# A change to a kernel

A Trainium2 kernel in Tile. Each change is traced through the code before it is run; then its result is given, and at the end why.

## The kernel

This version passes the check below.

~~~python
from contextlib import ExitStack
import concourse.bass as bass
import concourse.tile as tile
from concourse import mybir
from concourse.bass import ds, ts
from concourse.masks import make_causal_mask, make_identity
from concourse._compat import with_exitstack
F32 = mybir.dt.float32
I32 = mybir.dt.int32
AF = mybir.ActivationFunctionType
ALU = mybir.AluOpType
AX = mybir.AxisListType
ET = mybir.EngineType
PSUM = bass.MemoryType.PSUM
DRAM = bass.MemoryType.DRAM
P = 128
NEG = -1.0e30
BIG = 3.4e38
EPS = 1e-05
HD = 16
TOP_K = 6
NOWHERE = 1 << 20
GROUPS = (2, 4, 2)
SWAP = [(i + HD) % 32 for i in range(32)]
@with_exitstack
def attn_moe_postln_kernel(
    ctx: ExitStack,
    tc: tile.TileContext,
    x: bass.AP,
    w_qkv: bass.AP,
    w_out: bass.AP,
    gate_w: bass.AP,
    gate_b: bass.AP,
    w1: bass.AP,
    w3: bass.AP,
    w2: bass.AP,
    b1: bass.AP,
    b3: bass.AP,
    b2: bass.AP,
    out: bass.AP,
):
    nc = tc.nc
    B, S, D = x.shape
    NT = S // P
    ND = D // P
    E = gate_w.shape[1]
    EH = w1.shape[1] // (E + 2)
    HC = EH // 2
    HR = E * EH
    HS = 2 * EH
    WE = 2 * 2 * EH + 2 * D
    NH = (HR + HS + P - 1) // P
    NHS = NH - HR // P
    assert D == 2 * P and S == 512 and HR % P == 0 and sum(GROUPS) == B
    def rows(j):
        return min(P, HS - j * P)
    const = ctx.enter_context(tc.tile_pool(name="const", bufs=1))
    one = ctx.enter_context(tc.tile_pool(name="one", bufs=1))
    two = ctx.enter_context(tc.tile_pool(name="two", bufs=2))
    three = ctx.enter_context(tc.tile_pool(name="three", bufs=3))
    four = ctx.enter_context(tc.tile_pool(name="four", bufs=4))
    eight = ctx.enter_context(tc.tile_pool(name="eight", bufs=8))
    ten = ctx.enter_context(tc.tile_pool(name="ten", bufs=8))
    dram = ctx.enter_context(tc.tile_pool(name="dram", bufs=1, space=DRAM))
    ps_s = ctx.enter_context(tc.tile_pool(name="ps_s", bufs=4, space=PSUM))
    ps_o = ctx.enter_context(tc.tile_pool(name="ps_o", bufs=1, space=PSUM))
    ps = ctx.enter_context(tc.tile_pool(name="ps", bufs=3, space=PSUM))
    xts = {}
    def load_x(b):
        t = two.tile([P, NT, E + D], F32, tag="x", name=f"x_{b}")
        nc.sync.dma_start(out=t[:, :, E:], in_=x[b].rearrange("(t p) d -> p t d", p=P))
        xts[b] = t
    load_x(0)
    wqkv_sb = const.tile([P, ND, 3 * D], F32, name="wqkv_sb")
    nc.scalar.dma_start(out=wqkv_sb, in_=w_qkv.rearrange("(c p) n -> p c n", p=P))
    wout_sb = const.tile([P, ND, D], F32, name="wout_sb")
    nc.sync.dma_start(out=wout_sb, in_=w_out.rearrange("(c p) n -> p c n", p=P))
    gw_sb = const.tile([P, ND, E], F32, name="gw_sb")
    nc.sync.dma_start(out=gw_sb, in_=gate_w.rearrange("(c p) n -> p c n", p=P))
    gb_sb = const.tile([P, E], F32, name="gb_sb")
    nc.sync.dma_start(out=gb_sb, in_=gate_b.partition_broadcast(P))
    b1_sb = const.tile([P, NH], F32, name="b1_sb")
    nc.sync.dma_start(out=b1_sb, in_=b1)
    b3_sb = const.tile([P, NH], F32, name="b3_sb")
    nc.sync.dma_start(out=b3_sb, in_=b3)
    ws13_sb = const.tile([P, ND, 2 * HS], F32, name="ws13_sb")
    for i, w in enumerate((w1, w3)):
        nc.sync.dma_start(
            out=ws13_sb[:, :, ts(i, HS)], in_=w[:, HR:].rearrange("(c p) n -> p c n", p=P)
        )
    ws2_sb = const.tile([P, NHS, D], F32, name="ws2_sb")
    for j in range(NHS):
        r0 = HR + j * P
        nc.sync.dma_start(out=ws2_sb[: rows(j), j, :], in_=w2[r0 : r0 + rows(j), :])
    LAST = rows(NHS - 1)
    assert LAST < P and HC < P
    nc.sync.dma_start(out=ws2_sb[LAST : LAST + 1, NHS - 1, :], in_=b2[E : E + 1, :])
    load_x(1)
    we_sb = const.tile([P, E * WE], F32, name="we_sb")
    wev = we_sb.rearrange("p (e n) -> p e n", e=E)
    for c in range(ND):
        for i, w in enumerate((w1, w3)):
            nc.sync.dma_start(
                out=wev[:, :, (2 * c + i) * EH : (2 * c + i + 1) * EH],
                in_=w[ts(c, P), :HR].rearrange("p (e n) -> p e n", e=E),
            )
    for c in range(2):
        nc.sync.dma_start(
            out=wev[:HC, :, 4 * EH + c * D : 4 * EH + (c + 1) * D],
            in_=w2[:HR, :].rearrange("(e c p) d -> c p e d", c=2, p=HC)[c],
        )
    nc.sync.dma_start(
        out=wev[HC : HC + 1, :, 4 * EH + D :], in_=b2[:E, :].unsqueeze(0)
    )
    ident = const.tile([P, P], F32, name="ident")
    make_identity(nc, ident)
    none = const.tile([P, E + S], F32, name="none")
    mask = none[:, E:]
    nc.gpsimd.memset(mask[:, : S - P], 0.0)
    nc.vector.memset(none[:, :E].bitcast(I32), NOWHERE)
    make_causal_mask(nc, mask[:, S - P :], NEG)
    par = const.tile([P, 2], F32, name="par")
    nc.vector.tensor_reduce(
        par, ident.rearrange("p (g s i) -> p s g i", s=2, i=HD), AX.XY, ALU.add
    )
    lower = const.tile([P, E, E], F32, name="lower")
    nc.gpsimd.memset(lower, 1.0)
    nc.gpsimd.affine_select(
        out=lower,
        in_=lower,
        pattern=[[1, E], [-1, E]],
        compare_op=ALU.is_gt,
        fill=0.0,
        base=0,
        channel_multiplier=0,
    )
    ones = const.tile([P, P], F32, name="ones")
    nc.gpsimd.memset(ones, 1.0)
    before = const.tile([P, P], F32, name="before")
    nc.gpsimd.affine_select(
        out=before,
        in_=ones,
        pattern=[[1, P]],
        compare_op=ALU.is_gt,
        fill=0.0,
        base=0,
        channel_multiplier=-1,
    )
    kio = const.tile([P, TOP_K], F32, name="kio")
    nc.gpsimd.iota(
        kio, [[1, TOP_K]], base=0, channel_multiplier=0, allow_small_or_imprecise_dtypes=True
    )
    eio = const.tile([P, E], F32, name="eio")
    nc.gpsimd.iota(
        eio, [[1, E]], base=0, channel_multiplier=0, allow_small_or_imprecise_dtypes=True
    )
    pio = const.tile([P, 1], F32, name="pio")
    nc.gpsimd.iota(
        pio, [[0, 1]], base=0, channel_multiplier=1, allow_small_or_imprecise_dtypes=True
    )
    pio6 = const.tile([P, 1], F32, name="pio6")
    nc.gpsimd.iota(
        pio6, [[0, 1]], base=0, channel_multiplier=TOP_K, allow_small_or_imprecise_dtypes=True
    )
    tio = const.tile([P, NT * max(GROUPS)], F32, name="tio")
    nc.gpsimd.iota(
        tio,
        [[P, NT * max(GROUPS)]],
        base=0,
        channel_multiplier=0,
        allow_small_or_imprecise_dtypes=True,
    )
    nhalf = const.tile([P, 1], F32, name="nhalf")
    nc.gpsimd.memset(nhalf, -0.5)
    hbs1 = const.tile([P, NHS], F32, name="hbs1")
    nc.vector.tensor_scalar_mul(hbs1, b1_sb[:, HR // P :], 0.5)
    bs3_sb = b3_sb[:, HR // P :]
    v2 = const.tile([P, NT, 8, 3, HD], F32, name="v2")
    nc.gpsimd.memset(v2, 1.0)
    hTs = []
    for i in range(2):
        t = const.tile([P, 2, P], F32, tag=f"hT{i}", name=f"hT{i}")
        nc.gpsimd.memset(t, 1.0)
        hTs.append(t)
    sh_last = const.tile([P, S], F32, name="sh_last")
    nc.gpsimd.memset(sh_last, 1.0)
    flats = dram.tile([2, HR], F32, tag="flats", name="flats")
    shift = dram.tile([E, 2 * EH], F32, tag="shift", name="shift")
    def shifts():
        for i, b_sb in enumerate((b1_sb, b3_sb)):
            pt = ps.tile([HR // P, P], F32, tag="ps", name=f"bt_{i}")
            nc.tensor.transpose(pt, b_sb[:, : HR // P], ident)
            bt = two.tile([HR // P, P], F32, tag="xgT", name=f"bts_{i}")
            nc.vector.tensor_copy(bt, pt)
            nc.sync.dma_start(out=flats[i].rearrange("(j p) -> j p", p=P), in_=bt)
        lack = ten.tile([E, 2, EH], F32, tag="eT", name="lack")
        nc.sync.dma_start(out=lack, in_=flats.rearrange("i (e n) -> e i n", e=E))
        for c in range(ND):
            have = four.tile([E, 2, EH], F32, tag="yg", name=f"have_{c}")
            for i, w in enumerate((w1, w3)):
                nc.sync.dma_start(
                    out=have[:, i, :],
                    in_=w[(c + 1) * P - 1, :HR].rearrange("(e n) -> e n", e=E),
                )
            nc.vector.tensor_sub(lack, lack, have)
        nc.vector.tensor_scalar_mul(lack, lack, 0.5)
        nc.sync.dma_start(out=shift, in_=lack.rearrange("e i n -> e (i n)"))
    def shift_weights(e):
        c = four.tile([P, 2 * EH], F32, tag="yg", name=f"shift_{e}")
        nc.sync.dma_start(out=c, in_=shift[e].partition_broadcast(P))
        w = wev[:, e, : 4 * EH].rearrange("p (c n) -> p c n", c=ND)
        nc.vector.tensor_add(w, w, c.unsqueeze(1).to_broadcast([P, ND, 2 * EH]))
    def moments(xt, nm):
        st = four.tile([P, nc.vector.BN_STATS_DIM], F32, tag="st", name=f"st_{nm}")
        nc.vector.bn_stats(st, xt)
        mv = four.tile([P, nc.vector.BN_AGGR_DIM], F32, tag="mv", name=f"mv_{nm}")
        nc.vector.bn_aggr(mv, st)
        rstd = four.tile([P, 1], F32, tag="rstd", name=f"rstd_{nm}")
        nc.vector.tensor_scalar_add(mv[:, 1:2], mv[:, 1:2], EPS)
        nc.gpsimd.tensor_tensor(rstd, mv[:, 1:2], nhalf, ALU.pow)
        return mv, rstd
    def scale(xt, mv, rstd):
        nc.vector.tensor_scalar(xt, xt, mv[:, 0:1], rstd, ALU.subtract, ALU.mult)
    class Group:
        pass
    groups, group_of = [], {}
    for g, n in enumerate(GROUPS):
        o = Group()
        o.g = g
        o.batches = list(range(sum(GROUPS[:g]), sum(GROUPS[: g + 1])))
        o.cap = n * S + P
        o.tiles = n * S * TOP_K // P + E - 1
        assert o.tiles <= P
        o.xs = dram.tile([(E * o.cap) + E * P, E + D], F32, tag=f"xs{g}", name=f"xs_{g}")
        o.ys = dram.tile([n * S * TOP_K, D], F32, tag=f"ys{g}", name=f"ys_{g}")
        o.acc = dram.tile([n * S, D], F32, tag=f"acc{g}", name=f"acc_{g}")
        o.count = None
        o.scatters = []
        groups.append(o)
        for b in o.batches:
            group_of[b] = o
    x1Ts, kept = {}, {}
    clock = {"now": 0}
    due = {}
    def later(n, fn):
        due.setdefault(clock["now"] + n, ([], []))[n > 1].append(fn)
    vals = []
    for i in range(2):
        t = const.tile([P, 3, E], F32, tag=f"vals{i}", name=f"vals{i}")
        nc.gpsimd.tensor_copy(t[:, 1, :], eio)
        vals.append(t)
    def attention(b):
        grp = group_of[b]
        st = {}
        def transpose_x():
            xT = st["xT"] = one.tile([P, ND, S], F32, tag="xT", name=f"xT_{b}")
            for c in range(ND):
                tp = ps.tile([P, S], F32, tag="ps", name=f"xp_{b}_{c}")
                for t in range(NT):
                    nc.tensor.transpose(tp[:, ts(t, P)], xts[b][:, t, E + c * P : E + (c + 1) * P], ident)
                nc.scalar.copy(xT[:, c, :], tp)
        def project_qk(m):
            xT = st["xT"]
            if m == 0:
                st["qT"] = one.tile([P, ND, 2, S], F32, tag="qT", name=f"qT_{b}")
                st["kT"] = one.tile([P, ND, S], F32, tag="kT", name=f"kT_{b}")
            qT, kT = st["qT"], st["kT"]
            for w in range(2):
                pr = ps.tile([P, S], F32, tag="ps", name=f"qk_{b}_{m}_{w}")
                for c in range(ND):
                    nc.tensor.matmul(
                        pr,
                        lhsT=wqkv_sb[:, c, w * D + m * P : w * D + (m + 1) * P],
                        rhs=xT[:, c, :],
                        start=(c == 0),
                        stop=(c == ND - 1),
                    )
                if w == 0:
                    for i in range(2):
                        nc.vector.tensor_scalar_mul(qT[:, m, i, :], pr, par[:, i : i + 1])
                else:
                    nc.scalar.copy(kT[:, m, :], pr)
        def project_v():
            xT = st["xT"]
            for t in range(NT):
                pv = ps.tile([P, D], F32, tag="ps", name=f"v_{b}_{t}")
                for c in range(ND):
                    nc.tensor.matmul(
                        pv,
                        lhsT=xT[:, c, ts(t, P)],
                        rhs=wqkv_sb[:, c, 2 * D : 3 * D],
                        start=(c == 0),
                        stop=(c == ND - 1),
                    )
                (nc.scalar.copy if t % 2 else nc.vector.tensor_copy)(
                    v2[:, t, :, ::2, :], pv.rearrange("p (g s i) -> p g s i", s=2, i=HD)
                )
        def scores(q, m, s):
            n = (q + 1) * P
            qT, kT = st["qT"], st["kT"]
            es = []
            nb = four.tile([P, 4], F32, tag="nb", name=f"nb_{b}_{q}_{m}_{s}")
            scs = []
            for r in range(4):
                sc = ps_s.tile([P, S], F32, tag="sc", name=f"sc_{b}_{q}_{m}_{s}_{r}")
                nc.tensor.matmul(
                    sc[:, :n],
                    lhsT=qT[ts(r, 32), m, s, ts(q, P)],
                    rhs=kT[ts(r, 32), m, :n],
                    start=True,
                    stop=True,
                )
                scs.append(sc)
            for r in range(4):
                e = eight.tile([P, S], F32, tag="e", name=f"e_{b}_{q}_{m}_{s}_{r}")
                nc.vector.tensor_tensor_reduce(
                    out=e[:, :n],
                    in0=scs[r][:, :n],
                    in1=mask[:, S - n :],
                    scale=-0.25,
                    scalar=BIG,
                    op0=ALU.add,
                    op1=ALU.min,
                    accum_out=nb[:, r : r + 1],
                )
                nc.gpsimd.tensor_scalar(
                    e[:, :n], e[:, :n], -1.0, nb[:, r : r + 1], ALU.mult, ALU.add
                )
                es.append(e)
            return es
        def turn_weights(q, m, s, es):
            eTs = []
            for k in range(q + 1):
                tp = ps.tile([P, S], F32, tag="ps", name=f"tp_{b}_{q}_{m}_{s}_{k}")
                for r in range(4):
                    nc.tensor.transpose(tp[:, ts(r, P)], es[r][:, ts(k, P)], ident)
                eT = ten.tile([P, S], F32, tag="eT", name=f"eT_{b}_{q}_{m}_{s}_{k}")
                nc.scalar.activation(eT, tp, AF.Exp)
                eTs.append(eT)
            return eTs
        def weighted_v(q, m, s, eTs, po):
            for k in range(q + 1):
                for r in range(4):
                    nc.tensor.matmul(
                        po[ts(r, 32), m, s, :],
                        lhsT=v2[:, k, 4 * m + r, s : s + 2, :].rearrange("p h i -> p (h i)"),
                        rhs=eTs[k][:, ts(r, P)],
                        start=(k == 0),
                        stop=(k == q),
                    )
        def normalize(q, m, po, aT):
            nm = f"{b}_{q}_{m}"
            po = po[:, m]
            t = []
            for i in range(2):
                a = two.tile([P, P], F32, tag=f"t{i}", name=f"t{i}_{nm}")
                nc.scalar.mul(a, po[:, i, :], par[:, 1:2])
                t.append(a)
            later(1, lambda: divide(nm, m, po, t, aT))
        def divide(nm, m, po, t, aT):
            den = two.tile([P, P], F32, tag="den", name=f"den_{nm}")
            nc.vector.scalar_tensor_tensor(
                t[0], po[:, 1, :], par[:, 0:1], t[0], ALU.mult, ALU.add
            )
            nc.vector.stream_shuffle(den, t[0], SWAP)
            nc.vector.reciprocal(den, den)
            nc.vector.scalar_tensor_tensor(
                t[1], po[:, 0, :], par[:, 0:1], t[1], ALU.mult, ALU.add
            )
            nc.vector.tensor_mul(aT[:, m, :], t[1], den)
        def finish_tokens(t, aT):
            pr = ps.tile([P, D], F32, tag="ps", name=f"pr_{b}_{t}")
            for c in range(ND):
                nc.tensor.matmul(
                    pr,
                    lhsT=aT[:, c, :],
                    rhs=wout_sb[:, c, :],
                    start=(c == 0),
                    stop=(c == ND - 1),
                )
            xt = xts[b]
            nc.vector.tensor_add(xt[:, t, E:], pr, xt[:, t, E:])
            mv, rstd = moments(xt[:, t, E:], f"a_{b}_{t}")
            later(1, lambda: scale(xt[:, t, E:], mv, rstd))
        def transpose_tokens(t):
            tp = ps.tile([P, ND, P], F32, tag="ps", name=f"x1p_{b}_{t}")
            for c in range(ND):
                nc.tensor.transpose(tp[:, c, :], xts[b][:, t, E + c * P : E + (c + 1) * P], ident)
            if t == 0:
                x1Ts[b] = one.tile([P, ND, S], F32, tag="x1T", name=f"x1T_{b}")
            nc.scalar.copy(x1Ts[b][:, :, ts(t, P)], tp)
        def gate(t):
            pl = ps.tile([P, E], F32, tag="ps", name=f"pl_{b}_{t}")
            for c in range(ND):
                nc.tensor.matmul(
                    pl,
                    lhsT=x1Ts[b][:, c, ts(t, P)],
                    rhs=gw_sb[:, c, :],
                    start=(c == 0),
                    stop=(c == ND - 1),
                )
            nm = f"{b}_{t}"
            shp = [P, E]
            nmx = two.tile([P, 1], F32, tag="nmx", name=f"nmx_{nm}")
            nc.vector.tensor_reduce(nmx, pl, AX.X, ALU.max, negate=True)
            ex = two.tile(shp, F32, tag="ex", name=f"ex_{nm}")
            sm = two.tile([P, 1], F32, tag="sm", name=f"sm_{nm}")
            nc.scalar.activation(ex, pl, AF.Exp, bias=nmx[:, 0:1], accum_out=sm[:, 0:1])
            later(1, lambda: compare(t, ex, sm))
        def compare(t, ex, sm):
            nm = f"{b}_{t}"
            shp = [P, E]
            nc.vector.reciprocal(sm, sm)
            v = vals[t % 2]
            pb = v[:, 2, :]
            nc.vector.tensor_scalar_mul(pb, ex, sm[:, 0:1])
            bi = two.tile(shp, F32, tag="bi", name=f"bi_{nm}")
            nc.vector.tensor_add(bi, pb, gb_sb)
            shp2 = [P, E, E]
            bj = bi.unsqueeze(1).to_broadcast(shp2)
            bii = bi.unsqueeze(2).to_broadcast(shp2)
            gt = one.tile(shp2, F32, tag="ohc", name=f"gt_{nm}")
            eq = one.tile(shp2, F32, tag="all3", name=f"eq_{nm}")
            nc.vector.tensor_tensor(gt, bj, bii, ALU.is_gt)
            nc.vector.tensor_tensor(eq, bj, bii, ALU.is_equal)
            nc.gpsimd.tensor_mul(eq, eq, lower)
            nc.gpsimd.tensor_add(gt, gt, eq)
            later(1, lambda: choose(t, gt))
        def choose(t, gt):
            nm = f"{b}_{t}"
            shp = [P, E]
            rank = two.tile(shp, F32, tag="rank", name=f"rank_{nm}")
            nc.vector.tensor_reduce(rank, gt, AX.X, ALU.add)
            sel = two.tile(shp, F32, tag="sel", name=f"sel_{nm}")
            nc.vector.tensor_scalar(sel, rank, TOP_K - 0.5, None, ALU.is_lt)
            st["gate", t] = rank, sel
        def place(t):
            nm = f"{b}_{t}"
            rank, sel = st.pop(("gate", t))
            v = vals[t % 2]
            cnt = ps.tile([P, 2, E], F32, tag="ps", name=f"cnt_{nm}")
            for i, w in enumerate((before, ones)):
                nc.tensor.matmul(cnt[:, i, :], lhsT=w, rhs=sel, start=True, stop=True)
            run = four.tile([P, E], F32, tag="run", name=f"run_{nm}")
            if grp.count is None:
                nc.vector.tensor_copy(v[:, 0, :], cnt[:, 0, :])
                nc.vector.tensor_copy(run, cnt[:, 1, :])
            else:
                nc.vector.tensor_add(v[:, 0, :], cnt[:, 0, :], grp.count)
                nc.vector.tensor_add(run, cnt[:, 1, :], grp.count)
            grp.count = run
            first = ((b - grp.batches[0]) * S + t * P) * TOP_K
            nc.vector.tensor_scalar(
                xts[b][:, t, :E].bitcast(I32), rank, pio6[:, 0:1], float(first), ALU.add, ALU.add
            )
            oh = two.tile([P, TOP_K, E], F32, tag="oh", name=f"oh_{nm}")
            nc.vector.tensor_tensor(
                oh,
                rank.unsqueeze(1).to_broadcast([P, TOP_K, E]),
                kio.unsqueeze(2).to_broadcast([P, TOP_K, E]),
                ALU.is_equal,
            )
            shp3 = [P, TOP_K, 3, E]
            all3 = one.tile(shp3, F32, tag="all3", name=f"all3_{nm}")
            nc.gpsimd.tensor_mul(
                all3, oh.unsqueeze(2).to_broadcast(shp3), v.unsqueeze(1).to_broadcast(shp3)
            )
            later(1, lambda: keep(t, all3))
        def keep(t, all3):
            nm = f"{b}_{t}"
            kp = two.tile([P, 3, TOP_K], F32, tag="kp", name=f"kp_{nm}")
            nc.vector.tensor_reduce(kp.rearrange("p i k -> p k i"), all3, AX.X, ALU.add)
            if t == 0:
                kept[b] = eight.tile([P, NT, TOP_K], F32, tag="kept", name=f"kept_{b}")
            nc.vector.tensor_copy(kept[b][:, t], kp[:, 2])
            idi = two.tile([P, TOP_K], I32, tag="idi", name=f"idi_{nm}")
            nc.vector.scalar_tensor_tensor(
                idi, kp[:, 1], float(grp.cap), kp[:, 0], ALU.mult, ALU.add
            )
            st["idi", t] = idi
        def send(t, k0):
            idi = st["idi", t]
            for k in (k0, k0 + 1):
                d = nc.gpsimd.indirect_dma_start(
                    out=grp.xs,
                    out_offset=bass.IndirectOffsetOnAxis(ap=idi[:, k : k + 1], axis=0),
                    in_=xts[b][:, t, :],
                    in_offset=None,
                )
                key = f"scatter_{grp.g}"
                tc.declare_no_dep(
                    d.ins, group=key, reason="scatters of a group write disjoint slots"
                )
                tc.add_to_no_dep_group(key, d.ins)
        steps = [(q, m, s) for q in range(NT) for m in range(ND) for s in range(2)]
        done = {}
        def front(i):
            if i < len(steps):
                done[i] = scores(*steps[i])
        def back(i):
            add_up(i)
            if 1 <= i <= len(steps):
                done[i - 1] = turn_weights(*steps[i - 1], done[i - 1])
        def add_up(i):
            if not 0 <= i - 2 < len(steps):
                return
            q, m, s = steps[i - 2]
            if (m, s) == (0, 0):
                done["po"] = ps_o.tile([P, ND, 2, P], F32, tag="po", name=f"po_{b}_{q}")
                done["aT"] = one.tile([P, ND, P], F32, tag="aT", name=f"aT_{b}_{q}")
            weighted_v(q, m, s, done.pop(i - 2), done["po"])
            if s == 1:
                normalize(q, m, done["po"], done["aT"])
            if (m, s) == (ND - 1, 1):
                aT = done["aT"]
                later(2, lambda: finish_tokens(q, aT))
                later(4, lambda: transpose_tokens(q))
                later(5, lambda: gate(q))
                later(8, lambda: place(q))
                for i in range(3):
                    later(9 + i, lambda i=i: send(q, 2 * i))
        first = [transpose_x, lambda: project_qk(0), lambda: project_qk(1), project_v]
        units = [
            (lambda i=i: front(i), lambda i=i: back(i)) for i in range(len(steps) + 2)
        ]
        return first, units
    def shared_units(b):
        grp = group_of[b]
        hs = {}
        def hidden(j):
            n, x1T = rows(j), x1Ts[b]
            pa = ps.tile([P, S], F32, tag="ps", name=f"pa_{b}_{j}")
            pb = ps.tile([P, S], F32, tag="ps", name=f"pb_{b}_{j}")
            for i, acc in enumerate((pa, pb)):
                for c in range(ND):
                    nc.tensor.matmul(
                        acc[:n, :],
                        lhsT=ws13_sb[:, c, i * HS + j * P : i * HS + j * P + n],
                        rhs=x1T[:, c, :],
                        start=(c == 0),
                        stop=(c == ND - 1),
                    )
            ha = ten.tile([P, S], F32, tag="eT", name=f"sha_{b}_{j}")
            nc.scalar.activation(
                ha[:n, :], pa[:n, :], AF.Identity, bias=hbs1[:n, j : j + 1], scale=0.5
            )
            h = sh_last
            if j < NHS - 1:
                h = two.tile([P, S], F32, tag="sh", name=f"sh_{b}_{j}")
            nc.scalar.activation(h[:n, :], ha[:n, :], AF.Tanh)
            hb = ten.tile([P, S], F32, tag="eT", name=f"shb_{b}_{j}")
            nc.vector.scalar_tensor_tensor(
                hb[:n, :], pb[:n, :], bs3_sb[:n, j : j + 1], ha[:n, :], ALU.add, ALU.mult
            )
            hs[j] = h
            later(
                1,
                lambda: nc.vector.scalar_tensor_tensor(
                    h[:n, :], h[:n, :], 1.0, hb[:n, :], ALU.add, ALU.mult
                ),
            )
        def collect(t):
            py = ps.tile([P, D], F32, tag="ps", name=f"spy_{b}_{t}")
            for j in range(NHS):
                n = rows(j) + (j == NHS - 1)
                nc.tensor.matmul(
                    py,
                    lhsT=hs[j][:n, ts(t, P)],
                    rhs=ws2_sb[:n, j, :],
                    start=(j == 0),
                    stop=(j == NHS - 1),
                )
            z = xts[b][:, t, E:]
            nc.vector.tensor_add(z, py, z)
            at = (b - grp.batches[0]) * S + t * P
            nc.sync.dma_start(out=grp.acc[at : at + P, :], in_=z)
        units = [lambda j=j: hidden(j) for j in range(NHS)]
        units += [lambda t=t: collect(t) for t in range(NT)]
        return units
    why = "clamped on the chip, and a count of what it counts"
    def table(grp):
        g = grp.g
        nx = NT * len(grp.batches)
        shp = [P, E, nx]
        cmp = one.tile(shp, F32, tag="ohc", name=f"cmp_{g}")
        nc.vector.tensor_tensor(
            cmp,
            grp.count.unsqueeze(2).to_broadcast(shp),
            tio[:, :nx].unsqueeze(1).to_broadcast(shp),
            ALU.is_gt,
        )
        n = two.tile([P, E], F32, tag="ntile", name=f"ntile_{g}")
        nc.vector.tensor_reduce(n, cmp, AX.X, ALU.add)
        lo = one.tile([P, E, E], F32, tag="all3", name=f"lo_{g}")
        nc.vector.tensor_mul(lo, lower, n.unsqueeze(1).to_broadcast([P, E, E]))
        first = four.tile([P, E], F32, tag="first", name=f"first_{g}")
        grp.first = first
        nc.vector.tensor_reduce(first, lo, AX.X, ALU.add)
        past = two.tile([P, E], F32, tag="past", name=f"past_{g}")
        nc.vector.tensor_add(past, first, n)
        nc.vector.tensor_scalar(past, past, pio[:, 0:1], None, ALU.is_le)
        er = two.tile([P, 2], F32, tag="er", name=f"er_{g}")
        nc.vector.tensor_reduce(er[:, 0:1], past, AX.X, ALU.add)
        nc.vector.tensor_mul(past, past, n)
        i0 = two.tile([P, 1], F32, tag="i0", name=f"i0_{g}")
        nc.vector.tensor_reduce(i0, past, AX.X, ALU.add)
        nc.vector.tensor_sub(i0, pio, i0)
        nc.vector.tensor_scalar(i0, i0, float(P), None, ALU.mult)
        nc.vector.scalar_tensor_tensor(
            er[:, 1:2], er[:, 0:1], float(grp.cap), i0, ALU.mult, ALU.add
        )
        nc.vector.tensor_scalar(
            er[:, 1:2], er[:, 1:2], float(E * grp.cap + (E - 1) * P), None, ALU.min
        )
        nc.vector.tensor_scalar(er[:, 0:1], er[:, 0:1], float(E - 1), None, ALU.min)
        grp.er = er
        ends = two.tile([1, E], I32, tag="ends", name=f"ends_{g}")
        nc.vector.scalar_tensor_tensor(
            ends, eio[0:1, :], float(grp.cap), grp.count[0:1, :], ALU.mult, ALU.add
        )
        key = f"scatter_{g}"
        fills = []
        for i in range(0, E, 4):
            _, at = nc.values_load_multi_w_load_instructions(
                ends[0:1, i : i + 4],
                engines=[ET.SP],
                min_val=0,
                max_val=E * grp.cap,
                skip_runtime_bounds_check_because=why,
            )
            for r in at:
                fills.append(nc.sync.dma_start(out=grp.xs[ds(r, P), :], in_=none[:, : E + D]))
        fills.append(
            nc.sync.dma_start(
                out=grp.xs[E * grp.cap :, :].rearrange("(p n) d -> p n d", n=E),
                in_=none[:, : E + D].unsqueeze(1).to_broadcast([P, E, E + D]),
            )
        )
        for d in fills:
            tc.declare_no_dep(d.ins, group=key, reason="these slots are no token's")
            tc.add_to_no_dep_group(key, d.ins)
    def spread(grp):
        g = grp.g
        rows_ps = []
        for i in range(2):
            pt = ps.tile([1, P], F32, tag="ps", name=f"pt_{g}_{i}")
            nc.tensor.transpose(pt, grp.er[:, i : i + 1], ident)
            ti = two.tile([1, P], I32, tag=f"ti{i}", name=f"ti_{g}_{i}")
            nc.vector.tensor_copy(ti, pt)
            rows_ps.append(ti)
        grp.te, grp.tr = rows_ps
    def expert_units(grp):
        g = grp.g
        st = {"bank": 0}
        def bank(name, shape):
            st["bank"] += 1
            if g == len(groups) - 1 and st["bank"] % 2:
                return ps_s.tile(shape, F32, tag="sc", name=name)
            return ps.tile(shape, F32, tag="ps", name=name)
        def fetch(j):
            if j >= grp.tiles:
                return
            if j % 4 == 0:
                n = min(4, grp.tiles - j)
                _, st["e"] = nc.values_load_multi_w_load_instructions(
                    grp.te[0:1, j : j + n],
                    engines=[ET.PE, ET.SP],
                    min_val=0,
                    max_val=E - 1,
                    skip_runtime_bounds_check_because=why,
                )
                _, st["r"] = nc.values_load_multi_w_load_instructions(
                    grp.tr[0:1, j : j + n],
                    engines=[ET.SP],
                    min_val=0,
                    max_val=E * grp.cap + (E - 1) * P,
                    skip_runtime_bounds_check_because=why,
                )
            e, r = st["e"][j % 4], st["r"][j % 4]
            xg = three.tile([P, D], F32, tag="xg", name=f"xg_{g}_{j}")
            nc.sync.dma_start(out=xg, in_=grp.xs[ds(r, P), E:])
            at = eight.tile([P, 1], F32, tag="yat", name=f"yat_{g}_{j}")
            nc.sync.dma_start(out=at, in_=grp.xs[ds(r, P), ds(e, 1)])
            st["xg", j] = xg, e
            st["at", j] = at
        def turn(j):
            tp = bank(f"tb_{g}_{j}", [P, 4, P])
            if j + 1 < grp.tiles:
                xg = st["xg", j + 1][0]
                for c in range(ND):
                    nc.tensor.transpose(tp[:, c, :], xg[:, ts(c, P)], ident)
            if 0 <= j - 2:
                h, e = st["h", j - 2]
                for c in range(2):
                    nc.tensor.transpose(tp[:HC, 2 + c, :], h[:, ts(c, HC)], ident)
            if j + 1 < grp.tiles:
                xgT = two.tile([P, ND, P], F32, tag="xgT", name=f"xgT_{g}_{j}")
                nc.scalar.activation(
                    xgT, tp[:, :ND, :], AF.Identity, bias=ident[:, P - 1 :]
                )
                st["xgT", j + 1] = xgT
            if 0 <= j - 2:
                hT = hTs[j % 2]
                nc.scalar.copy(hT[:HC], tp[:HC, 2:, :])
                st["hT", j - 2] = hT
        def up(j):
            e = st["xg", j][1]
            xgT = st["xgT", j]
            pab = bank(f"pab_{g}_{j}", [P, 2 * EH])
            for c in range(ND):
                nc.tensor.matmul(
                    pab,
                    lhsT=xgT[:, c, :],
                    rhs=we_sb[:, ds(e * WE + c * 2 * EH, 2 * EH)],
                    start=(c == 0),
                    stop=(c == ND - 1),
                )
            h = three.tile([P, EH], F32, tag="h", name=f"h_{g}_{j}")
            nc.scalar.activation(h, pab[:, :EH], AF.Tanh, scale=0.5)
            nc.vector.scalar_tensor_tensor(h, h, 1.0, pab[:, :EH], ALU.add, ALU.mult)
            nc.vector.scalar_tensor_tensor(h, h, 0.5, pab[:, EH:], ALU.mult, ALU.mult)
            st["h", j] = h, e
        def down(j):
            if j < 0:
                return
            hT, e = st["hT", j], st["h", j][1]
            py = bank(f"py_{g}_{j}", [P, D])
            for c in range(2):
                nc.tensor.matmul(
                    py,
                    lhsT=hT[: HC + c, c, :],
                    rhs=we_sb[: HC + c, ds(e * WE + 4 * EH + c * D, D)],
                    start=(c == 0),
                    stop=(c == 1),
                )
            y = three.tile([P, D], F32, tag="y", name=f"y_{g}_{j}")
            nc.scalar.copy(y, py)
            d = nc.gpsimd.indirect_dma_start(
                out=grp.ys,
                out_offset=bass.IndirectOffsetOnAxis(ap=st["at", j].bitcast(I32), axis=0),
                in_=y,
                in_offset=None,
                bounds_check=len(grp.batches) * S * TOP_K - 1,
                oob_is_err=False,
            )
            key = f"rows_{g}"
            tc.declare_no_dep(d.ins, group=key, reason="a token's six rows are different rows")
            tc.add_to_no_dep_group(key, d.ins)
        def start():
            for j in range(3):
                fetch(j)
            turn(-1)
        units = [start]
        for j in range(grp.tiles + 2):
            def unit(j=j):
                fetch(j + 3)
                turn(j)
                if j < grp.tiles:
                    up(j)
                down(j - 2)
            units.append(unit)
        return units
    def combine_units(grp):
        tiles = [(b, t) for b in grp.batches for t in range(NT)]
        st = {}
        def load(i):
            if i >= len(tiles):
                return
            b, t = tiles[i]
            at = (b - grp.batches[0]) * S + t * P
            o = three.tile([P, D], F32, tag="o", name=f"o_{b}_{t}")
            nc.sync.dma_start(out=o, in_=grp.acc[at : at + P, :])
            yk = []
            for k in range(0, TOP_K, 2):
                pool, tag = (eight, "e") if grp.g else (four, "yg")
                y2 = pool.tile([P, 2, D], F32, tag=tag, name=f"yg_{b}_{t}_{k}")
                nc.sync.dma_start(
                    out=y2,
                    in_=grp.ys[at * TOP_K : (at + P) * TOP_K, :].rearrange(
                        "(p k) d -> p k d", k=TOP_K
                    )[:, k : k + 2, :],
                )
                yk += [y2[:, 0, :], y2[:, 1, :]]
            st[i] = o, yk
        def total(i):
            b, t = tiles[i]
            o, yk = st.pop(i)
            for k, y in enumerate(yk):
                nc.vector.scalar_tensor_tensor(
                    o, y, kept[b][:, t, k : k + 1], o, ALU.mult, ALU.add
                )
            st["last", i] = o, *moments(o, f"f_{b}_{t}")
        def leave(i):
            if i < 0:
                return
            b, t = tiles[i]
            o, mv, rstd = st.pop(("last", i))
            scale(o, mv, rstd)
            nc.sync.dma_start(out=out[b, ts(t, P), :], in_=o)
        units = [lambda: load(0)]
        for i in range(len(tiles)):
            units.append(lambda i=i: (load(i + 1), total(i), leave(i - 1)))
        units.append(lambda: leave(len(tiles) - 1))
        return units
    parts = [attention(b) for b in range(B)]
    line, sent = [], {}
    def nothing():
        pass
    def add(fn, behind=nothing):
        line.append((fn, behind))
    for fn in parts[0][0]:
        add(fn)
    rest = []
    for b in range(B):
        own = parts[b][1]
        for i, (fn, behind) in enumerate(own[:-2]):
            if i >= 5 and rest:
                add(lambda fn=fn, also=rest.pop(0): (fn(), also()), behind)
            else:
                add(fn, behind)
        nxt = parts[b + 1][0] if b + 1 < B else [nothing] * 4
        add(lambda a=own[-2][0], c=nxt[0]: (a(), c()), own[-2][1])
        add(lambda a=own[-1][0], c=nxt[1]: (a(), c()), own[-1][1])
        sent[b] = len(line) - 1 + 11
        add(nxt[2])
        add(nxt[3])
        rest = shared_units(b)
        if b + 2 < B:
            rest.append(lambda b=b: load_x(b + 2))
    for _ in range(10):
        add(nothing)
    for fn in rest:
        add(fn)
    LEAD = 7
    starts = [sent[g.batches[-1]] for g in groups]
    beside = {}
    def put(at, fn):
        beside.setdefault(min(at, len(line)), []).append(fn)
    put(10, shifts)
    for e in range(E):
        put(14 + e, lambda e=e: shift_weights(e))
    for g, grp in enumerate(groups):
        put(starts[g], lambda grp=grp: table(grp))
        put(starts[g] + 2, lambda grp=grp: spread(grp))
        units = expert_units(grp)
        put(starts[g] + 4, units[0])
        units = units[1:]
        if g >= 1:
            c = combine_units(groups[g - 1])
            k = max(1, len(units) // len(c))
            for i, u in enumerate(c):
                units.insert(min(len(units), 8 + i * (k + 1)), u)
        lo = starts[g] + LEAD
        hi = starts[g + 1] + LEAD if g + 1 < len(groups) else lo
        for i, u in enumerate(units):
            put(lo + (hi - lo) * i // len(units), u)
    with tc.manual_schedule(engines={ET.PE, ET.DVE, ET.Activation}):
        for i, (fn, behind) in enumerate(line):
            clock["now"] = i
            ends, then = due.pop(i, ([], []))
            for f in ends:
                f()
            fn()
            for f in then:
                f()
            for f in beside.pop(i, []):
                f()
            behind()
        for i in sorted(beside):
            for f in beside[i]:
                f()
        for fn in combine_units(groups[-1]):
            fn()
_INS = ["x", "w_qkv", "w_out", "gate_w", "gate_b", "w1", "w3", "w2", "b1", "b3", "b2"]
def kernel(**inputs):
    import numpy as np
    import concourse.bacc as bacc
    from concourse.bass_utils import run_bass_kernel_spmd
    f = {k[3:]: np.asarray(v) for k, v in inputs.items()}
    d = f["attn_x"].shape[-1]
    def units(routed, shared):
        return np.concatenate([routed.reshape(-1, d), shared]).T
    def columns(routed, shared):
        a = np.concatenate([routed.reshape(-1), shared])
        return np.pad(a, (0, -a.size % P)).reshape(-1, P).T
    given = {
        "x": f["attn_x"],
        "w_qkv": f["attn_w_qkv"],
        "w_out": f["attn_w_out"],
        "gate_w": f["ffn_gate_w"].T,
        "gate_b": f["ffn_gate_b"],
        "w1": units(f["ffn_w1"], f["ffn_ws1"]),
        "w3": units(f["ffn_w3"], f["ffn_ws3"]),
        "w2": np.concatenate(
            [f["ffn_w2"].transpose(0, 2, 1).reshape(-1, d), f["ffn_ws2"].T]
        ),
        "b1": columns(f["ffn_b1"], f["ffn_bs1"]),
        "b3": columns(f["ffn_b3"], f["ffn_bs3"]),
        "b2": np.concatenate([f["ffn_b2"], f["ffn_bs2"][None]]),
    }
    nc = bacc.Bacc("TRN2", target_bir_lowering=False, num_devices=1)
    arrays, args = {}, []
    for name in _INS:
        a = np.ascontiguousarray(given[name])
        arrays[f"in_{name}"] = a
        args.append(
            nc.dram_tensor(
                f"in_{name}", a.shape, mybir.dt.from_np(a.dtype), kind="ExternalInput"
            ).ap()
        )
    o = nc.dram_tensor("out_0", f["attn_x"].shape, F32, kind="ExternalOutput").ap()
    with tile.TileContext(nc) as tc:
        attn_moe_postln_kernel(tc, *args, o)
    r = run_bass_kernel_spmd(nc, [arrays], core_ids=[0])
    return r.results[0]["out_0"]
~~~

## The check

Each version is built for the chip and then run in the instruction-level simulator with its race detector on. The run must end, and the outputs must be finite and agree with the reference within bounds. A version can fail by a data race, a semaphore race, a deadlock, NaN or inf, wrong values, a read of memory that it has not written, or a refusal by the build. The simulator fills memory that was never written with NaN and refuses most reads of bytes that still belong to an earlier tile. Tile gives a tile its slot at its first write; tiles of one tag take their slots in the order in which the code first writes them, while other ready work may be reordered; a deadlock over slots is found when the kernel is built.

## Change 1, to the kernel above

~~~diff
--- before.py
+++ after.py
@@ -61,6 +61,7 @@
     four = ctx.enter_context(tc.tile_pool(name="four", bufs=4))
     eight = ctx.enter_context(tc.tile_pool(name="eight", bufs=8))
     ten = ctx.enter_context(tc.tile_pool(name="ten", bufs=8))
+    many = ctx.enter_context(tc.tile_pool(name="many", bufs=14))
     dram = ctx.enter_context(tc.tile_pool(name="dram", bufs=1, space=DRAM))
     ps_s = ctx.enter_context(tc.tile_pool(name="ps_s", bufs=4, space=PSUM))
     ps_o = ctx.enter_context(tc.tile_pool(name="ps_o", bufs=1, space=PSUM))
@@ -193,8 +194,11 @@
             bt = two.tile([HR // P, P], F32, tag="xgT", name=f"bts_{i}")
             nc.vector.tensor_copy(bt, pt)
             nc.sync.dma_start(out=flats[i].rearrange("(j p) -> j p", p=P), in_=bt)
+        later(6, load_shifts)
+    def load_shifts():
         lack = ten.tile([E, 2, EH], F32, tag="eT", name="lack")
         nc.sync.dma_start(out=lack, in_=flats.rearrange("i (e n) -> e i n", e=E))
+        haves = []
         for c in range(ND):
             have = four.tile([E, 2, EH], F32, tag="yg", name=f"have_{c}")
             for i, w in enumerate((w1, w3)):
@@ -202,14 +206,19 @@
                     out=have[:, i, :],
                     in_=w[(c + 1) * P - 1, :HR].rearrange("(e n) -> e n", e=E),
                 )
-            nc.vector.tensor_sub(lack, lack, have)
-        nc.vector.tensor_scalar_mul(lack, lack, 0.5)
-        nc.sync.dma_start(out=shift, in_=lack.rearrange("e i n -> e (i n)"))
+            haves.append(have)
+        def end_shifts():
+            for have in haves:
+                nc.vector.tensor_sub(lack, lack, have)
+            nc.vector.tensor_scalar_mul(lack, lack, 0.5)
+            nc.sync.dma_start(out=shift, in_=lack.rearrange("e i n -> e (i n)"))
+        later(6, end_shifts)
     def shift_weights(e):
         c = four.tile([P, 2 * EH], F32, tag="yg", name=f"shift_{e}")
         nc.sync.dma_start(out=c, in_=shift[e].partition_broadcast(P))
         w = wev[:, e, : 4 * EH].rearrange("p (c n) -> p c n", c=ND)
-        nc.vector.tensor_add(w, w, c.unsqueeze(1).to_broadcast([P, ND, 2 * EH]))
+        c = c.unsqueeze(1).to_broadcast([P, ND, 2 * EH])
+        later(2, lambda: nc.vector.tensor_add(w, w, c))
     def moments(xt, nm):
         st = four.tile([P, nc.vector.BN_STATS_DIM], F32, tag="st", name=f"st_{nm}")
         nc.vector.bn_stats(st, xt)
@@ -217,7 +226,8 @@
         nc.vector.bn_aggr(mv, st)
         rstd = four.tile([P, 1], F32, tag="rstd", name=f"rstd_{nm}")
         nc.vector.tensor_scalar_add(mv[:, 1:2], mv[:, 1:2], EPS)
-        nc.gpsimd.tensor_tensor(rstd, mv[:, 1:2], nhalf, ALU.pow)
+        with tc.high_priority(offset=300):
+            nc.gpsimd.tensor_tensor(rstd, mv[:, 1:2], nhalf, ALU.pow)
         return mv, rstd
     def scale(xt, mv, rstd):
         nc.vector.tensor_scalar(xt, xt, mv[:, 0:1], rstd, ALU.subtract, ALU.mult)
@@ -243,7 +253,7 @@
     clock = {"now": 0}
     due = {}
     def later(n, fn):
-        due.setdefault(clock["now"] + n, ([], []))[n > 1].append(fn)
+        due.setdefault(clock["now"] + n, ([], []))[n > 2].append(fn)
     vals = []
     for i in range(2):
         t = const.tile([P, 3, E], F32, tag=f"vals{i}", name=f"vals{i}")
@@ -277,7 +287,7 @@
                     )
                 if w == 0:
                     for i in range(2):
-                        nc.vector.tensor_scalar_mul(qT[:, m, i, :], pr, par[:, i : i + 1])
+                        nc.scalar.mul(qT[:, m, i, :], pr, par[:, i : i + 1])
                 else:
                     nc.scalar.copy(kT[:, m, :], pr)
         def project_v():
@@ -420,12 +430,13 @@
             bj = bi.unsqueeze(1).to_broadcast(shp2)
             bii = bi.unsqueeze(2).to_broadcast(shp2)
             gt = one.tile(shp2, F32, tag="ohc", name=f"gt_{nm}")
-            eq = one.tile(shp2, F32, tag="all3", name=f"eq_{nm}")
+            eq = one.tile(shp2, F32, tag="eq", name=f"eq_{nm}")
             nc.vector.tensor_tensor(gt, bj, bii, ALU.is_gt)
             nc.vector.tensor_tensor(eq, bj, bii, ALU.is_equal)
-            nc.gpsimd.tensor_mul(eq, eq, lower)
-            nc.gpsimd.tensor_add(gt, gt, eq)
-            later(1, lambda: choose(t, gt))
+            with tc.high_priority(offset=300):
+                nc.gpsimd.tensor_mul(eq, eq, lower)
+                nc.gpsimd.tensor_add(gt, gt, eq)
+            later(2, lambda: choose(t, gt))
         def choose(t, gt):
             nm = f"{b}_{t}"
             shp = [P, E]
@@ -462,10 +473,11 @@
             )
             shp3 = [P, TOP_K, 3, E]
             all3 = one.tile(shp3, F32, tag="all3", name=f"all3_{nm}")
-            nc.gpsimd.tensor_mul(
-                all3, oh.unsqueeze(2).to_broadcast(shp3), v.unsqueeze(1).to_broadcast(shp3)
-            )
-            later(1, lambda: keep(t, all3))
+            with tc.high_priority(offset=300):
+                nc.gpsimd.tensor_mul(
+                    all3, oh.unsqueeze(2).to_broadcast(shp3), v.unsqueeze(1).to_broadcast(shp3)
+                )
+            later(2, lambda: keep(t, all3))
         def keep(t, all3):
             nm = f"{b}_{t}"
             kp = two.tile([P, 3, TOP_K], F32, tag="kp", name=f"kp_{nm}")
@@ -513,12 +525,12 @@
                 normalize(q, m, done["po"], done["aT"])
             if (m, s) == (ND - 1, 1):
                 aT = done["aT"]
-                later(2, lambda: finish_tokens(q, aT))
-                later(4, lambda: transpose_tokens(q))
-                later(5, lambda: gate(q))
-                later(8, lambda: place(q))
+                later(3, lambda: finish_tokens(q, aT))
+                later(5, lambda: transpose_tokens(q))
+                later(6, lambda: gate(q))
+                later(10, lambda: place(q))
                 for i in range(3):
-                    later(9 + i, lambda i=i: send(q, 2 * i))
+                    later(13 + i, lambda i=i: send(q, 2 * i))
         first = [transpose_x, lambda: project_qk(0), lambda: project_qk(1), project_v]
         units = [
             (lambda i=i: front(i), lambda i=i: back(i)) for i in range(len(steps) + 2)
@@ -582,7 +594,7 @@
         g = grp.g
         nx = NT * len(grp.batches)
         shp = [P, E, nx]
-        cmp = one.tile(shp, F32, tag="ohc", name=f"cmp_{g}")
+        cmp = two.tile(shp, F32, tag="xgT", name=f"cmp_{g}")
         nc.vector.tensor_tensor(
             cmp,
             grp.count.unsqueeze(2).to_broadcast(shp),
@@ -591,7 +603,7 @@
         )
         n = two.tile([P, E], F32, tag="ntile", name=f"ntile_{g}")
         nc.vector.tensor_reduce(n, cmp, AX.X, ALU.add)
-        lo = one.tile([P, E, E], F32, tag="all3", name=f"lo_{g}")
+        lo = two.tile([P, E, E], F32, tag="xgT", name=f"lo_{g}")
         nc.vector.tensor_mul(lo, lower, n.unsqueeze(1).to_broadcast([P, E, E]))
         first = four.tile([P, E], F32, tag="first", name=f"first_{g}")
         grp.first = first
@@ -677,9 +689,10 @@
                     skip_runtime_bounds_check_because=why,
                 )
             e, r = st["e"][j % 4], st["r"][j % 4]
-            xg = three.tile([P, D], F32, tag="xg", name=f"xg_{g}_{j}")
+            pool, tag = (eight, "e") if g == len(groups) - 1 else (three, "xg")
+            xg = pool.tile([P, D], F32, tag=tag, name=f"xg_{g}_{j}")
             nc.sync.dma_start(out=xg, in_=grp.xs[ds(r, P), E:])
-            at = eight.tile([P, 1], F32, tag="yat", name=f"yat_{g}_{j}")
+            at = many.tile([P, 1], F32, tag="yat", name=f"yat_{g}_{j}")
             nc.sync.dma_start(out=at, in_=grp.xs[ds(r, P), ds(e, 1)])
             st["xg", j] = xg, e
             st["at", j] = at
@@ -746,14 +759,15 @@
             key = f"rows_{g}"
             tc.declare_no_dep(d.ins, group=key, reason="a token's six rows are different rows")
             tc.add_to_no_dep_group(key, d.ins)
+        ahead = 6 if g == len(groups) - 1 else 3
         def start():
-            for j in range(3):
+            for j in range(ahead):
                 fetch(j)
             turn(-1)
         units = [start]
         for j in range(grp.tiles + 2):
             def unit(j=j):
-                fetch(j + 3)
+                fetch(j + ahead)
                 turn(j)
                 if j < grp.tiles:
                     up(j)
@@ -768,11 +782,14 @@
                 return
             b, t = tiles[i]
             at = (b - grp.batches[0]) * S + t * P
-            o = three.tile([P, D], F32, tag="o", name=f"o_{b}_{t}")
+            pool, tag = (four, "yg") if grp.g else (three, "o")
+            o = pool.tile([P, D], F32, tag=tag, name=f"o_{b}_{t}")
             nc.sync.dma_start(out=o, in_=grp.acc[at : at + P, :])
             yk = []
             for k in range(0, TOP_K, 2):
-                pool, tag = (eight, "e") if grp.g else (four, "yg")
+                pool, tag = (ten, "eT") if grp.g else (four, "yg")
+                if grp is groups[-1] and i % 2:
+                    pool, tag = eight, "e"
                 y2 = pool.tile([P, 2, D], F32, tag=tag, name=f"yg_{b}_{t}_{k}")
                 nc.sync.dma_start(
                     out=y2,
@@ -797,9 +814,10 @@
             o, mv, rstd = st.pop(("last", i))
             scale(o, mv, rstd)
             nc.sync.dma_start(out=out[b, ts(t, P), :], in_=o)
-        units = [lambda: load(0)]
+        ahead = 2 if grp is groups[-1] else 1
+        units = [lambda: [load(i) for i in range(ahead)]]
         for i in range(len(tiles)):
-            units.append(lambda i=i: (load(i + 1), total(i), leave(i - 1)))
+            units.append(lambda i=i: (load(i + ahead), total(i), leave(i - 1)))
         units.append(lambda: leave(len(tiles) - 1))
         return units
     parts = [attention(b) for b in range(B)]
@@ -814,20 +832,20 @@
     for b in range(B):
         own = parts[b][1]
         for i, (fn, behind) in enumerate(own[:-2]):
-            if i >= 5 and rest:
+            if i >= 7 and rest:
                 add(lambda fn=fn, also=rest.pop(0): (fn(), also()), behind)
             else:
                 add(fn, behind)
         nxt = parts[b + 1][0] if b + 1 < B else [nothing] * 4
         add(lambda a=own[-2][0], c=nxt[0]: (a(), c()), own[-2][1])
         add(lambda a=own[-1][0], c=nxt[1]: (a(), c()), own[-1][1])
-        sent[b] = len(line) - 1 + 11
+        sent[b] = len(line) - 1 + 15
         add(nxt[2])
         add(nxt[3])
         rest = shared_units(b)
         if b + 2 < B:
             rest.append(lambda b=b: load_x(b + 2))
-    for _ in range(10):
+    for _ in range(14):
         add(nothing)
     for fn in rest:
         add(fn)
@@ -836,9 +854,9 @@
     beside = {}
     def put(at, fn):
         beside.setdefault(min(at, len(line)), []).append(fn)
-    put(10, shifts)
+    put(6, shifts)
     for e in range(E):
-        put(14 + e, lambda e=e: shift_weights(e))
+        put(22 + e, lambda e=e: shift_weights(e))
     for g, grp in enumerate(groups):
         put(starts[g], lambda grp=grp: table(grp))
         put(starts[g] + 2, lambda grp=grp: spread(grp))
~~~

### Trace

1. Hunks in order.
 - New pool `many` (14 slots) for `yat`.
 - `shifts` split into `shifts`, `load_shifts`, `end_shifts`; touches `eT` (`lack`), `yg` (`have`), DRAM `flats` and `shift`.
 - `shift_weights` adds through `later(2, ...)`; tag `yg`.
 - `rstd`, the `eq`/`gt` pair and `all3` on Pool get raised priority.
 - `later` puts n = 2 in the early list (`[n > 2]`).
 - `qT` written by ScalarE from PSUM `pr`.
 - `eq` gets its own tag; `choose` and `keep` at +2.
 - Token chain at +3, +5, +6, +10, +13..15.
 - `cmp` and `lo` move to `xgT` (2 slots).
 - Last group's `xg` moves to `e` (8 slots), six ahead.
 - Combine: `o` to `yg`, `y2` to `eT` or `e`, last group two ahead.
 - Shared units start at unit 7; `sent` +15; 14 idle entries; shift puts at 6 and 22+e.

2. Line positions. Batch b has base 4 + 20b, and unit i sits at base + i. `sent[0]` = 22 - 1 + 15 = 36, `starts` = 56, 136, 176. The last step of tile q is added up at unit u = 4q + 5.

3. Shifts. `shifts` at 6, `load_shifts` at 12, `end_shifts` at 18, first `shift_weights` at 22. The DRAM `flats` and `shift` are written before they are read in code order. Adds run at 24 + e, the last at 39 for E = 16 (E is not printed); the first expert work is at 60. At 24 the early list adds tile 0 before load 2, so in code order at most 2 of 4 `yg` slots are held. `later` is defined below these functions but is called only at run time. Closed.

4. Does `lack`, held from 12 to 18, starve `eT`? Eight slots come from a free pool, so seven remain. `add_up(i)` consumes a step's up to 4 tiles before `turn_weights` writes the next up to 4, and the release is by earlier PE matmuls. A strict rotation would block here, but slots are taken from those free. Closed.

5. Token chain at u: finish +3 (late list), scale +4, transpose +5, gate +6, compare +7, choose +9, place +10, keep +12 (early), sends +13, +14, +15. `st["gate", t]` is set at +9 and popped at +10; `idi` is set at +12 and used from +13. The next tile's keep is at +16, with two `idi` slots. `gt`, `eq` and `all3` are one-slot tags, reused four units later: `gt` +7 to +9 against +11, `all3` +10 to +12 against +14. `vals[t % 2]` is rewritten at +15, after the +10 read. Closed.

6. `aT` has one slot. `aT` of q is read by `finish_tokens` at 4q + 8, late list. `aT` of q+1 is first written by `divide` for m = 0: `normalize` at 4q + 7, then `later(1)` gives 4q + 8, early list. So the write precedes the old tile's last read in code order. Is that a deadlock?
 - DVE stops at `tensor_mul(aT[:, m, :], ...)` until the PE matmuls of `finish_tokens(q)` end.
 - PE before them in entry 4q + 8: the four score matmuls, whose `sc` slots were freed by DVE reads of unit 4q + 7, ahead of the stop.
 - At unit 8, `hidden(1)` takes `pa` and `pb`. `pb` is freed only by DVE after the stop, yet `pr` takes the third `ps` slot; the `tp` tiles before were freed by ScalarE.
 - At unit 12 a `collect` holds one `ps` tile; at unit 16 `transpose_x` has tiles freed by ScalarE.
 - For q = 3 the next batch writes `aT` at base + 24, after finish at base + 20.
 PE never needs DVE past the stop, so the cycle does not close. It costs a stall only.

7. Does a single per-engine order allow such a forward wait? The manual order names engines, and the release depends on all accessors. With E = 16 the passing code already has this: start of group 2 leaves its `xgT` held while group 1's ScalarE write of the next `xgT` waits for the `up` that PE reaches later. That supports it, as far as E = 16 holds.

8. Can `collect` change rows before `send` reads them? Last send of t = 3 is at base + 17 + 15 = base + 32, late list. `collect(3)` is at base + 20 + 7 + NHS + 3 = base + 30 + NHS. With NHS = 2 that is 32 in `fn`, before the late list, and wrong rows would be sent. With NHS = 3 it is 33. EH is not printed. `sh` has two slots holding NHS - 1 tiles until `collect`, so NHS is at most 3 and fits 3 exactly. The size stays the one unseen fact; 3 is the natural reading.

9. Does `rest` fit? Units 7 to 15 give 9 places; rest is NHS + 5 = 8. A leftover would be lost at `rest = shared_units(b)`, but HC < P bounds NHS at 4, so even 9 fits. `load_x(b+2)` lands at unit 14, before `transpose_x` at 16. `x1T` of the next batch is first written at unit 10, after `hidden(2)` at unit 9. Closed.

10. `table` in `xgT`. At 136 and 176 one `xgT` tile waits for a later `up`. `cmp` takes the other slot, is freed by its reduce, and `lo` takes it. With E = 16 and nx = 16 each is 256 floats, equal to the tag's 1 KiB. Closed.

11. Last group's fetch. Attention ended near 161, and start is at 180. At unit j the live `xg` are j+1..j+6, six of eight `e` slots. `yat` with E = 16: at 180 group 1 still holds about 105..109, plus six new makes 11; fetch 110 makes 12, within 14. Alone, j-2..j+6 is 9. PE keeps a few more expert indices in registers; the limit is not printed, and the growth is one block of four.

12. Combine. Group 1: `o` live i-1, i, i+1, 3 of 4 `yg`; `y2` 6 of 8 `eT`, after `hidden` is over in code. Group 2: `o` i-1..i+2, exactly 4 of 4; even i uses `eT`, 6 of 8; odd i uses `e`, 6 of 8, with every `xg` already read. `leave(i-1)` frees one before the next load. Group 0 is unchanged. Closed.

13. Operands. `nc.scalar.mul` reads fp32 PSUM and writes SBUF with a [P,1] scale, as `normalize` does; the Trainium skill on ScalarE permits both. Pool work under raised priority touches SBUF only, and `rstd` and `all3` keep their first-write order. Dependencies still come from accesses. Space grows by about 1 KiB for `eq` plus small `yat` slots.

14. End of line. Length is 162 + 2 + 14 + 7 = 185; the last sends are at 176, group 2's units at 183, and nothing due is left unpopped. `table(2)` at 176 follows the sends as it is in the `beside` list.

15. Weighing. No certain fault was found. The riskiest new access is the early write of the next `aT` in step 6, closed by the third `ps` slot for `pr` and by PE's freedom from later DVE work. Next is the one-entry margin of step 8. The forecast is a pass.

Verdict before the run: it passes the check (chance of passing: 82 in 100).

### Result

The version passed the check. It also gave the right result on a Trainium2 chip.

## Why change 1 passed

A near version deadlocked:

~~~text
DeadlockException: Deadlock detected!
Tile x_2_2289 (needed by I-2290, InstDMACopy from kernel.py::72) is waiting for a slot of tag 'x' of pool 'two' (bufs=2); all of that tag's slots are held by x_0_90, x_1_112.
Tile shift_4_1435 (needed by I-1436, InstDMACopy from kernel.py::218) is waiting for a slot of tag 'yg' of pool 'four' (bufs=4); all of that tag's slots are held by shift_0_1266, shift_1_1309, shift_2_1360, shift_3_1390.
Tile eq_0_1_1120 (needed by I-1122, InstTensorTensor from kernel.py::435) is waiting for a slot of tag 'all3' of pool 'one' (bufs=1); all of that tag's slots are held by all3_0_0_1057.
[cut]
~~~

From that version to this one:

~~~diff
--- before.py
+++ after.py
@@ -431,5 +431,5 @@
             bii = bi.unsqueeze(2).to_broadcast(shp2)
             gt = one.tile(shp2, F32, tag="ohc", name=f"gt_{nm}")
-            eq = one.tile(shp2, F32, tag="all3", name=f"eq_{nm}")
+            eq = one.tile(shp2, F32, tag="eq", name=f"eq_{nm}")
             nc.vector.tensor_tensor(gt, bj, bii, ALU.is_gt)
             nc.vector.tensor_tensor(eq, bj, bii, ALU.is_equal)
@@ -595,5 +595,5 @@
         nx = NT * len(grp.batches)
         shp = [P, E, nx]
-        cmp = one.tile(shp, F32, tag="ohc", name=f"cmp_{g}")
+        cmp = two.tile(shp, F32, tag="xgT", name=f"cmp_{g}")
         nc.vector.tensor_tensor(
             cmp,
@@ -604,5 +604,5 @@
         n = two.tile([P, E], F32, tag="ntile", name=f"ntile_{g}")
         nc.vector.tensor_reduce(n, cmp, AX.X, ALU.add)
-        lo = one.tile([P, E, E], F32, tag="all3", name=f"lo_{g}")
+        lo = two.tile([P, E, E], F32, tag="xgT", name=f"lo_{g}")
         nc.vector.tensor_mul(lo, lower, n.unsqueeze(1).to_broadcast([P, E, E]))
         first = four.tile([P, E], F32, tag="first", name=f"first_{g}")
~~~

The weakest place is a one-slot tag shared by two tiles, `all3`, first written by Pool, and `eq`, first written by DVE. `place` writes `all3` at +10 from a token tile's last `add_up`, and DVE frees it in `keep` at +12. The next tile's `compare` writes `eq` at +11.

With `eq` still in tag `all3`, that DVE write waits for a reduce that stands later in DVE's manual order, so the slot is never freed. The message names exactly this: `eq_0_1_1120` waits and `all3_0_0_1057` holds the slot. The `x` and `yg` waits likely follow from the stopped DVE. `tag="eq"` cuts the cycle. In the kernel before the change, `place` was at +8, `keep` at +9 and the next `compare` at +10.

Moving `cmp` prevents a second cycle of the same kind. `gt` for batch 2, tile 0 is written at entry 56 and read by `choose` at 58, while `table` of group 0 runs at 56, after it. A `cmp` in one-slot `ohc` would wait for `choose` behind it on DVE (not run separately). Before, `table` ran ahead of that `compare`. Moving `lo` is not needed by this count, since `all3` is free at 56.

The deciding rule, from the code and the message: under a manual order, a first write must not wait for a release later in that same engine's order.

The trace in hindsight. The forecast was right. Step 5 decided it: its lifetimes for `gt`, `eq` and `all3` are correct, and with separate tags they close the main risk. It never set `eq` at +11 against `all3` held to +12, the overlap that the new tag removes. Step 10 checked only that `cmp` fits in `xgT`, and missed that `ohc` is held by `gt` from 56 to 58.

Steps 8, 9 and 14 rested on an unprinted size, NHS = 3; steps 3, 7, 10 and 11 took E = 16, also unprinted. The pass settles the send-before-`collect` margin of step 8 and the early `aT` write of step 6 for the tested shapes.

To carry over. When a change delays the last reader of a one-slot tag under a manual engine order, list every tile of that tag, other helpers' included, and check that each next first write comes after the release in that engine's order.
